# A change to a kernel

A Trainium2 kernel in raw Bass. Each change is traced through the code before it is run; then its result is given, and at the end why.

## The inputs

From the reference program:

~~~python
kernel_name = 'mk_flamingo_gated_d2_seqx_r4_6a84ba'
~~~

The reference program's inputs, by name, type and shape:

~~~text
x: float32 [16, 128, 256]
ctx_1024: float32 [16, 128, 256]
mask_BxSxS2_ff1: float32 [16, 128, 128]
g_xattn: float32 [2]
g_ffn: float32 [2]
L0_xattn_igate_w: float32 [8, 768]
L0_xattn_igate_b: float32 [8]
L0_xattn_fgate_w: float32 [8, 768]
L0_xattn_fgate_b: float32 [8]
L0_xattn_ln_scale: float32 [256]
L0_ffn_router_w: float32 [8, 256]
L0_ffn_expert_bias: float32 [8]
L0_ffn_w1: float32 [8, 512, 256]
L0_ffn_w3: float32 [8, 512, 256]
L0_ffn_w2: float32 [8, 256, 512]
L0_ffn_sw1: float32 [2, 512, 256]
L0_ffn_sw3: float32 [2, 512, 256]
L0_ffn_sw2: float32 [2, 256, 512]
L1_xattn_Wq: float32 [256, 256]
L1_xattn_bq: float32 [256]
L1_xattn_Wk: float32 [256, 256]
L1_xattn_bk: float32 [256]
L1_xattn_Wv: float32 [256, 256]
L1_xattn_bv: float32 [256]
L1_ffn_router_w: float32 [16, 256]
L1_ffn_correction_bias: float32 [16]
L1_ffn_gate_w: float32 [16, 256, 64]
L1_ffn_up_w: float32 [16, 256, 64]
L1_ffn_down_w: float32 [16, 64, 256]
L1_ffn_shared_gate_w: float32 [512, 256]
L1_ffn_shared_up_w: float32 [512, 256]
L1_ffn_shared_down_w: float32 [256, 512]
~~~

## The kernel

This version passes the check below. Parts that the changes do not touch are left out, as marked.

~~~python
from contextlib import ExitStack
import math
import numpy as np
import concourse.bass as bass
from concourse import mybir
F32 = mybir.dt.float32
F32R = mybir.dt.float32r
U32 = mybir.dt.uint32
I32 = mybir.dt.int32
ALU = mybir.AluOpType
ACT = mybir.ActivationFunctionType
AX = mybir.AxisListType
ds = bass.ds
B, S, D = 16, 128, 256
KT = D // 128
T = B * S
CH = 4
NCH = B // CH
# ... lines 19 to 33 left out
WN = 6 * HID
NT = 2 * T // 128 + E0 - 1
# ... lines 36 to 42 left out
def norm_transpose(nc, tag, X, XNT, cst, XN=None, halves=None, beside=None,
                   products=None):
    half = CH // 2
    with ExitStack() as ctx:
        sb = lambda n, s, d=F32: ctx.enter_context(nc.sbuf_tensor(tag + n, s, d))
        sem = lambda n: ctx.enter_context(nc.semaphore(tag + n))
# ... lines 49 to 53 left out
        xn = XN if XN is not None else sb("xn", [128, B, D])
# ... lines 55 to 59 left out
        block = ctx.enter_context(nc.Block())
        if beside is not None:
            @block.sync
            def _(sp):
                beside.sync(sp)
            @block.gpsimd
            def _(pool):
                beside.pool(pool)
        @block.vector
        def _(dve):
            def finish(c):
# ... lines 71 to 75 left out
                for s in range(c * CH, c * CH + half):
                    last = dve.tensor_scalar(xn[:, s, :], X[:, s, :], mean_var[:, s, 0:1], rstd[:, s:s + 1],
                                             ALU.subtract, ALU.mult)
                last.then_inc(xn_dve, 1)
            def low_halves(c):
                dve.wait_ge(hi_ready, c + 1)
                for k in range(KT):
                    last = dve.tensor_tensor(halves[1][:, k, c * 512:(c + 1) * 512], turned[c % 2][k][:],
                                             halves[0][:, k, c * 512:(c + 1) * 512].bitcast(F32), ALU.subtract)
                last.then_inc(turned_free, 1)
            for c in range(NCH + 1):
                if c < NCH:
                    for s in range(c * CH, (c + 1) * CH):
                        dve.bn_stats(stats[:, s, :], X[:, s, :])
# ... lines 90 to 95 left out
                if c >= 2 and halves is not None:
                    low_halves(c - 2)
            if halves is not None:
                low_halves(NCH - 1)
        @block.tensor
        def _(pe):
            if products is not None:
                products.before(pe)
            for c in range(NCH + 1):
                if c < NCH:
                    pe.wait_ge(xn_dve, c + 1)
                    pe.wait_ge(xn_act, c + 1)
                    if c >= 2:
                        pe.wait_ge(turned_free, c - 1)
                    for k in range(KT):
                        for j in range(CH):
                            last = pe.transpose(turned[c % 2][k][:, j * 128:(j + 1) * 128],
                                                xn[:, c * CH + j, k * 128:(k + 1) * 128], cst[:, C_ID:C_ID + 128])
                    last.then_inc(turned_ready, 1)
                if c >= 1 and products is not None:
                    pe.wait_ge(turned_free, c)
                    products.chunk(pe, c - 1)
        @block.scalar
        def _(act):
            def normalise(c):
                act.wait_ge(rstd_ready, c + 1)
                for s in range(c * CH + half, (c + 1) * CH):
                    last = act.activation(xn[:, s, :], X[:, s, :], ACT.Identity, bias=shift[:, s:s + 1],
                                          scale=rstd[:, s:s + 1])
                last.then_inc(xn_act, 1)
            def keep(c):
                act.wait_ge(turned_ready, c + 1)
                dst = XNT if halves is None else halves[0]
                for k in range(KT):
                    last = act.copy(dst[:, k, c * 512:(c + 1) * 512], turned[c % 2][k][:])
                last.then_inc(turned_free if halves is None else hi_ready, 1)
# ... lines 132 to 140 left out
class RouterLogits:
    def __init__(self, logits, halves, rw, rw_ready):
        self.logits, self.halves, self.rw, self.rw_ready = logits, halves, rw, rw_ready
    def before(self, pe):
        pe.wait_ge(self.rw_ready, 1)
    def chunk(self, pe, c):
        E = self.rw.shape[3]
        hi, lo = self.halves
        for s in range(c * CH, (c + 1) * CH):
            at = 2 * s * E
            for k in range(KT):
                tokens = slice(s * 128, (s + 1) * 128)
                pe.matmul(self.logits[:, at:at + 2 * E], hi[:, k, tokens], self.rw[:, :, k, :],
                          start=(s == 0 and k == 0), stop=False, skip_group_check=True)
                pe.matmul(self.logits[:, at:at + E], lo[:, k, tokens], self.rw[:, 0, k, :],
                          start=False, stop=(k == KT - 1), skip_group_check=True)
class GateProducts:
    def __init__(self, ctx, nc, gate_ps, XNT, ctxT, wg, loaded, blank, blank_ready, xg_dram, slots_blank):
        self.blank, self.blank_ready, self.xg_dram, self.slots_blank = blank, blank_ready, xg_dram, slots_blank
        self.gate_ps, self.XNT, self.ctxT, self.wg, self.loaded = gate_ps, XNT, ctxT, wg, loaded
        self.w_ctx = ctx.enter_context(nc.sbuf_tensor("wg_ctx", [128, KT, 16], F32))
        self.added = ctx.enter_context(nc.semaphore("wg_added"))
    def sync(self, sp):
        sp.wait_ge(self.blank_ready, 1)
        sp.dma_start(self.xg_dram.rearrange("(i p) d -> p i d", p=128), self.blank[:]).then_inc(self.slots_blank, 16)
    def pool(self, pool):
        pool.wait_ge(self.loaded, 16 * 4)
        pool.tensor_tensor(self.w_ctx[:], self.wg[:, KT:2 * KT], self.wg[:, 2 * KT:3 * KT], ALU.add
                           ).then_inc(self.added, 1)
# ... lines 170 to 179 left out
def gates(nc, gate_ps, cst, bg, AT, ET, m_dram):
    with ExitStack() as ctx:
        sb = lambda n, s, d=F32: ctx.enter_context(nc.sbuf_tensor("g_" + n, s, d))
        sem = lambda n: ctx.enter_context(nc.semaphore("g_" + n))
# ... lines 184 to 192 left out
        block = ctx.enter_context(nc.Block())
        @block.sync
        def _(sp):
            sp.wait_ge(max_ready, 1)
            sp.dma_start(m_dram, m_row[:]).then_inc(m_stored, 16)
            sp.wait_ge(m_stored, 16)
        @block.tensor
        def _(pe):
            pe.wait_ge(tok_ready, 1)
            for g in range(2):
                last = pe.transpose(row_ps[:, g * 128:(g + 1) * 128],
                                    gate_tok[:, g, :, :].rearrange("p s h -> p (s h)"), cst[:, C_ID:C_ID + 128])
            last.then_inc(row_ready, 1)
            pe.wait_ge(exp_ready, 1)
            pe.transpose(tok_ps[:, 0:128], a_row[:], cst[:, C_ID:C_ID + 128])
            pe.transpose(tok_ps[:, 128:256], e_row[:], cst[:, C_ID:C_ID + 128]).then_inc(back_ready, 1)
        @block.vector
        def _(dve):
            dve.memset(ones[:], 1.0)
            dve.tensor_tensor(gate_tok[:].rearrange("p g s h -> p s g h"),
                              gate_ps[:, 0:256].rearrange("p (s g h) -> p s g h", s=B, g=2),
                              bg[:].rearrange("p (o g h) -> p o g h", o=1, g=2).broadcast_to([128, B, 2, NH0]),
                              ALU.add).then_inc(tok_ready, 1)
# ... lines 216 to 224 left out
            dve.tensor_tensor_scan(cs[:], ones[:], logf[:], 0.0, ALU.mult, ALU.add)
# ... lines 226 to 230 left out
            dve.tensor_tensor(ml[:], cs[:], m_row[:], ALU.add)
# ... lines 232 to 234 left out
            dve.tensor_scalar(ET, tok_ps[:, 128:256], CELL_EPS * ROOT0, None, ALU.add)
        @block.scalar
        def _(act):
            act.wait_ge(abs_ready, 1)
            act.activation(ef[:], absf[:], ACT.Exp, scale=-1.0).then_inc(act_chain, 1)
            act.wait_ge(act_chain, 1)
            act.activation(lf[:], ef[:], ACT.Ln, bias=1.0).then_inc(ln_ready, 1)
            act.wait_ge(max_ready, 1)
            act.activation(e_row[:], ml[:], ACT.Exp, bias=cst[:, C_LNR:C_LNR + 1], scale=-1.0).then_inc(exp_ready, 1)
def cell(nc, X, XNT, ctxT_dram, ctx_dram, m_dram, cst, AT, ET, g_in, g_tanh, lns, ln_tanh,
         slots_blank):
    with ExitStack() as ctx:
        sb = lambda n, s, d=F32: ctx.enter_context(nc.sbuf_tensor("c_" + n, s, d))
        sem = lambda n: ctx.enter_context(nc.semaphore("c_" + n))
# ... lines 249 to 258 left out
        h = sb("h", [128, B, D])
# ... lines 260 to 270 left out
        block = ctx.enter_context(nc.Block())
# ... lines 272 to 282 left out
        after = lambda p, nth: (1 - p, nth + p)
# ... lines 284 to 286 left out
        def _(sp):
            def load(s, p, nth):
                wait(sp, expo_ready, s - 1)
                sp.dma_start(mrow[p][:].rearrange("p h t -> p (h t)"),
                             m_dram.rearrange("(b h) t -> b (h t)", b=B)[ds(s, 1)]
                             .broadcast_to([128, NH0 * 128])).then_inc(m_loaded[p], 16)
                wait(sp, score_ready, s - 1)
                sp.dma_start(keyT[p][:], ctxT_dram[:, :, tokens(s)]).then_inc(k_loaded[p], 16)
                wait(sp, v_ready, s - 1)
                sp.dma_start(val[p][:].rearrange("p h d -> p (h d)"),
                             ctx_dram[ds(s, 1)].rearrange("o p d -> (o p) d")).then_inc(v_loaded[p], 16)
            over(sp, load)
            sp.wait_ge(slots_blank, 16)
        @block.gpsimd
        def _(pool):
            for p in range(2):
                pool.memset(val1[p][:], 1.0)
            pool.drain()
            def prepare(s, p, nth):
                wait(pool, score_ready, s - 1)
                for k in range(KT):
                    last = pool.tensor_tensor(
                        qbd[p][:, k],
                        XNT[:, k, tokens(s)].rearrange("p (o t) -> p o t", o=1).broadcast_to([128, 4, 128]),
                        cst[:, C_BD0:C_BD0 + 4].rearrange("p (h o) -> p h o", o=1).broadcast_to([128, 4, 128]),
                        ALU.mult)
                last.then_inc(q_ready, 1)
                pool.wait_ge(v_loaded[p], nth * 16)
                wait(pool, pv_ready, s - 1)
                pool.tensor_tensor(val1[p][:, :, 0:DH0], val[p][:],
                                   cst[:, C_ONE:C_ONE + 1].rearrange("p (a b) -> p a b", a=1)
                                   .broadcast_to([128, NH0, DH0]), ALU.mult).then_inc(v_ready, 1)
            over(pool, prepare)
# ... lines 320 to 341 left out
        def _(act):
            act.activation(g_tanh[:], g_in[:], ACT.Tanh).then_inc(tanh_ready, 1)
            def decay(s, p, nth):
                act.wait_ge(expo_ready, s + 1)
                wait(act, cmat_ready, s - 1)
                act.activation(dmat[p][:], expo[p][:], ACT.Exp, scale=-1.0).then_inc(dmat_ready, 1)
            over(act, decay)
            act.wait_ge(hvar_ready, 1)
            act.activation(hstd[:], hmv[:, :, 1], ACT.Sqrt, bias=cst[:, C_EPS:C_EPS + 1]).then_inc(hstd_ready, 1)
        @block.vector
        def _(dve):
# ... lines 353 to 360 left out
            def finish(s, p):
# ... lines 362 to 367 left out
                dve.scalar_tensor_tensor(rsum[:], den[:], CELL_EPS * ROOT0, ET[:, ds(s * 8, 8)], ALU.add, ALU.max)
# ... lines 369 to 390 left out
            dve.tensor_scalar(ln_tanh[:], lns[:], g_tanh[:, 0:1], None, ALU.mult)
# ... lines 392 to 403 left out
            for s in range(B):
                dve.scalar_tensor_tensor(X[:, s, :], h[:, s, :], hrstd[:, s:s + 1], X[:, s, :], ALU.mult, ALU.add)
def attention(nc, X, XNT, ctxT_dram, mask_dram, w_dram, bq_dram, bv_dram, cst, tanh_col):
    HH = NH1 // 2
    with ExitStack() as ctx:
        sb = lambda n, s, d=F32: ctx.enter_context(nc.sbuf_tensor("a_" + n, s, d))
        sem = lambda n: ctx.enter_context(nc.semaphore("a_" + n))
        pb = lambda n: ctx.enter_context(nc.psum_tensor("a_" + n, [128, 512], F32))
        two = lambda f, n, *a: [f(f"{n}{p}", *a) for p in range(2)]
        w = sb("w", [128, 3, KT, D])
        bqk = sb("bqk", [128, 2, KT])
        bv = sb("bv", [128, D])
# ... lines 416 to 425 left out
        o_sb = sb("o_sb", [128, D])
# ... lines 427 to 437 left out
        block = ctx.enter_context(nc.Block())
# ... lines 439 to 453 left out
        def _(sp):
            sp.dma_start(w[:], w_dram.rearrange("w p k n -> p w k n")).then_inc(w_loaded, 16)
            sp.dma_start(bqk[:], bq_dram).then_inc(w_loaded, 16)
            sp.dma_start(bv[:], bv_dram.rearrange("(o n) -> o n", o=1).broadcast_to([128, D])).then_inc(w_loaded, 16)
            def load(s, p):
                wait(sp, proj_ready, 2 * s - 2)
                sp.dma_start(keyT[p][:], ctxT_dram[:, :, tokens(s)]).then_inc(k_loaded[p], 16)
                wait(sp, pen_ready, s - 1)
                sp.dma_start(msk[p][:], mask_dram[ds(s, 1)].rearrange("o q k -> (o q) k")).then_inc(m_loaded[p], 16)
            over(sp, load)
# ... lines 464 to 595 left out
        def _(dve):
            dve.wait_ge(w_loaded, 48)
            dve.wait_ge(ones_ready, 1)
            def keep_v(s, p):
                dve.wait_ge(proj_ready, 2 * s + 2)
                wait(dve, pv_ready, 4 * s - 4)
                dve.tensor_tensor(v1[p][:, :, 0:DH1], proj[:, 0:256].rearrange("p (h d) -> p h d", h=NH1),
                                  bv[:].rearrange("p (h d) -> p h d", h=NH1), ALU.add).then_inc(v_ready, 1)
            def soft(s, p, q):
# ... lines 605 to 609 left out
                for g in range(2):
                    last = dve.scalar_tensor_tensor(sc[p][q][:, 4 * g:4 * g + 4], rep(pen[p][:], 4), math.sqrt(DH1),
                                                    score[q][g][:].rearrange("p (h t) -> p h t", h=4),
                                                    ALU.mult, ALU.add)
                last.then_inc(score_free, 1)
                dve.drain()
                red = dve.tensor_reduce(mx[q][:], sc[p][q][:], AX.X, ALU.max)
# ... lines 617 to 621 left out
            def finish(s):
# ... lines 623 to 626 left out
                dve.tensor_scalar(rs2[:], rs[:], tanh_col, None, ALU.mult)
# ... lines 628 to 630 left out
                dve.drain()
                xs = X[:, ds(s, 1), :].rearrange("p o d -> p (o d)")
                dve.tensor_tensor(xs, xs, o_sb[:], ALU.add)
            def body(s, p):
                soft(s, p, 0)
                soft(s, p, 1)
                if not isinstance(s, int) or s < B - 1:
                    keep_v(s + 1, 1 - p)
                if not isinstance(s, int) or s > 0:
                    finish(s - 1)
            keep_v(0, 0)
            over(dve, body)
            finish(B - 1)
def top1(dve, src, oh, mx, rev, shape):
    bc = lambda a: a.rearrange("p g (k o) -> p g k o", o=1).broadcast_to(shape)
    dve.tensor_reduce(mx, src, AX.X, ALU.max)
    dve.drain()
    dve.tensor_tensor(oh, src, bc(mx), ALU.is_equal)
    dve.drain()
    dve.tensor_tensor(oh, oh, rev, ALU.mult)
    dve.drain()
    dve.tensor_reduce(mx, oh, AX.X, ALU.max)
# ... lines 653 to 659 stand in the diff
        eb = sb("eb", [128, E0])
        lg, oh0, oh1, l2 = (sb(n, [128, B, 1, E0]) for n in ("lg", "oh0", "oh1", "l2"))
        scratch, m1, m2, e2, w1 = (sb(n, [128, B, 1]) for n in ("scratch", "m1", "m2", "e2", "w1"))
        chosen, total, running, pos = (sb(n, [128, E0, B]) for n in ("chosen", "total", "running", "pos"))
        over = sb("over", [128, E0, B])
        ntile, tile_end, base = (sb(n, [128, E0]) for n in ("ntile", "tile_end", "base"))
        slot_f = sb("slot_f", [128, B, 2])
        ended = sb("ended", [1, NT, E0])
        expert_f, expert_c = sb("expert_f", [1, NT]), sb("expert_c", [1, NT])
        count_ps = ctx.enter_context(nc.psum_tensor("r0_count", [128, 512], F32))
        loaded, diff_ready, exp_ready = sem("loaded"), sem("diff_ready"), sem("exp_ready")
        chosen_ready, counts_ready = sem("chosen_ready"), sem("counts_ready")
        block = ctx.enter_context(nc.Block())
        @block.sync
# ... lines 674 to 683 stand in the diff
            flat = chosen[:].rearrange("p e s -> p (e s)")
            pe.matmul(count_ps[:, 0:128], cst[:, C_TRI:C_TRI + 128], flat, start=True, stop=True)
            pe.matmul(count_ps[:, 128:256], cst[:, C_ONES:C_ONES + 128], flat, start=True, stop=True
                      ).then_inc(counts_ready, 1)
        @block.scalar
        def _(act):
            act.wait_ge(diff_ready, 1)
            act.activation(e2[:], w1[:], ACT.Exp).then_inc(exp_ready, 1)
        @block.vector
        def _(dve):
            dve.wait_ge(loaded, 16)
            shape = [128, B, 1, E0]
            rev = cst[:, C_REV:C_REV + E0].rearrange("p (a b e) -> p a b e", a=1, b=1).broadcast_to(shape)
            flat = lambda a: a[:].rearrange("p s b e -> p (s b e)")
            parts = ps[:, 0:2 * B * E0].rearrange("p (s b e) -> p s b e", s=B, b=2)
            dve.tensor_copy(l2[:], parts[:, :, 1:2, :])
            dve.drain()
            dve.tensor_tensor(oh0[:], l2[:], parts[:, :, 0:1, :], ALU.add)
            dve.drain()
            dve.tensor_tensor(lg[:], oh0[:],
                              eb[:].rearrange("p (a b e) -> p a b e", a=1, b=1).broadcast_to(shape), ALU.add)
            dve.drain()
            dve.tensor_reduce(m1[:], lg[:], AX.X, ALU.max)
            top1(dve, lg[:], oh0[:], scratch[:], rev, shape)
            dve.scalar_tensor_tensor(flat(l2), flat(oh0), -BIG, flat(lg), ALU.mult, ALU.add)
            dve.drain()
            dve.tensor_reduce(m2[:], l2[:], AX.X, ALU.max)
            top1(dve, l2[:], oh1[:], scratch[:], rev, shape)
            dve.tensor_tensor(chosen[:].rearrange("p e s -> p s e"), oh0[:].rearrange("p s b e -> p s (b e)"),
                              oh1[:].rearrange("p s b e -> p s (b e)"), ALU.add).then_inc(chosen_ready, 1)
            dve.tensor_tensor(w1[:], m2[:], m1[:], ALU.subtract)
            dve.drain().then_inc(diff_ready, 1)
            dve.wait_ge(exp_ready, 1)
            dve.tensor_scalar(m1[:], e2[:], 1.0, None, ALU.add)
# ... lines 718 to 720 left out
            dve.tensor_scalar(slot_weight[:, :, 0:1], m2[:], tanh_col, None, ALU.mult)
            dve.drain()
            dve.tensor_tensor(slot_weight[:, :, 1:2], slot_weight[:, :, 0:1], e2[:], ALU.mult)
# ... lines 724 to 727 left out
            dve.tensor_tensor_scan(cols(running), cst[:, C_KEEP:C_KEEP + 128], cols(total), 0.0, ALU.mult, ALU.add)
# ... lines 729 to 733 left out
            dve.tensor_reduce(ntile[:], over[:], AX.X, ALU.add)
            dve.drain()
            dve.tensor_tensor_scan(tile_end[:], cst[:, C_ONES:C_ONES + E0], ntile[:], 0.0, ALU.mult, ALU.add)
# ... lines 737 to 740 left out
            dve.scalar_tensor_tensor(running[:], base[:].rearrange("p (e o) -> p e o", o=1).broadcast_to([128, E0, B]),
                                     128.0, running[:], ALU.mult, ALU.add)
            dve.drain()
            dve.tensor_tensor(cols(pos), count_ps[:, 0:128], cols(running), ALU.add)
# ... lines 745 to 749 left out
            for k, part in enumerate((total, over)):
                dve.tensor_reduce(slot_f[:, :, k:k + 1].rearrange("p s k -> p (s k)"), part[:].rearrange("p e s -> p s e"),
                                  AX.X, ALU.add)
# ... lines 753 to 756 left out
            dve.tensor_copy(slots[:], slot_f[:].rearrange("p s k -> p k s"))
            dve.tensor_reduce(expert_f[:], ended[:], AX.X, ALU.add)
# ... lines 759 to 761 left out
            dve.tensor_copy(tile_expert[:], expert_c[:])
def routed_tiles(nc, W, w_dram, first_late, xg_dram, y_dram, tile_expert, cst):
    with ExitStack() as ctx:
        sb = lambda n, s, d=F32: ctx.enter_context(nc.sbuf_tensor("t_" + n, s, d))
        sem = lambda n: ctx.enter_context(nc.semaphore("t_" + n))
        pb = lambda n: ctx.enter_context(nc.psum_tensor("t_" + n, [128, 512], F32))
        two = lambda f, n, *a: [f(f"{n}{p}", *a) for p in range(2)]
        x = two(sb, "x", [128, D + 1])
# ... lines 770 to 774 left out
        y = two(sb, "y", [128, D])
# ... lines 776 to 783 left out
        block = ctx.enter_context(nc.Block())
# ... lines 785 to 798 left out
        def _(sp):
            for e in range(first_late, E0):
                sp.dma_start(W[:, e, :], w_dram[NSH0 + e]).then_inc(w_loaded, 16)
            def load(i, p, nth):
                wait(sp, xt_ready, i - 1)
                wait(sp, dest_ready, i - 1)
                sp.dma_start(x[p][:], xg_dram[ds(i * 128, 128), :]).then_inc(x_loaded[p], 16)
            over(sp, load)
        @block.gpsimd
        def _(pool):
            def send(i, p, nth):
                pool.wait_ge(y_ready, i + 1)
                pool.sem_inc(sent, 1)
                pool.indirect_dma_start(y_dram, bass.IndirectOffsetOnAxis(ap=dest[p][:].bitcast(U32), axis=0), y[p][:],
                                        None).then_inc(y_stored[p], 16)
            over(pool, send)
            for p in range(2):
                pool.wait_ge(y_stored[p], 16 * ((NT + 1 - p) // 2))
        @block.tensor
        def _(pe):
# ... lines 819 to 825 left out
            def product(i, p, out, part, ready, e):
                if part == 0:
                    pe.wait_ge(xT_ready, i + 1)
                wait(pe, hid_ready, i - 1)
                for k in range(KT):
                    at = (part * KT + k) * HID
# ... lines 832 to 841 left out
            def down(i, p, e):
                pe.wait_ge(hidT_ready, i + 1)
                wait(pe, y_ready, i - 1)
                for h in range(HT):
                    at = 2 * KT * HID + h * D
                    last = pe.matmul(y_ps[p][:, 0:D], hidT[p][:, h], W[:, ds(e, 1), at:at + D],
                                     start=(h == 0), stop=(h == HT - 1))
                last.then_inc(down_ready, 1)
            expert = lambda i: pe.value_load(tile_expert[0:1, ds(i, 1)], min_val=0, max_val=E0 - 1)
# ... lines 851 to 869 left out
        def _(act):
            def body(i, p, nth):
                act.wait_ge(gate_ready, i + 1)
                wait(act, hid_ready, i - 1)
                act.activation(act_g[p][:], gate[p][:], ACT.Silu).then_inc(silu_ready, 1)
                act.wait_ge(ht_ready, i + 1)
                wait(act, down_ready, i - 1)
                act.copy(hidT[p][:].rearrange("p h t -> p (h t)"), h_turned[:]).then_inc(hidT_ready, 1)
            over(act, body)
        @block.vector
        def _(dve):
            def keep_x(i, p):
                dve.wait_ge(xt_ready, i + 1)
                wait(dve, up_ready, i - 1)
                dve.tensor_copy(xT[p][:].rearrange("p k t -> p (k t)"), x_turned[:, 0:D]).then_inc(xT_ready, 1)
                dve.tensor_copy(next_dest[p][:], x[p][:, D:D + 1].bitcast(I32)).then_inc(dest_ready, 1)
            def body(i, p, nth):
# ... lines 887 to 896 left out
                dve.tensor_scalar(y[p][:], y_ps[p][:, 0:D], 1.0, None, ALU.mult)
# ... lines 898 to 902 left out
def combine(nc, X, y_dram, slot_weight):
    with ExitStack() as ctx:
        picked = ctx.enter_context(nc.sbuf_tensor("m_picked", [128, 2, B, D], F32))
        loaded = [[ctx.enter_context(nc.semaphore(f"m_loaded{c}{k}")) for k in range(2)] for c in range(NCH)]
        block = ctx.enter_context(nc.Block())
        @block.sync
        def _(sp):
            rows = y_dram[0:2 * T, :].rearrange("(k s p) d -> p k s d", k=2, s=B)
            for c in range(NCH):
                for k in range(2):
                    part = slice(c * CH, (c + 1) * CH)
                    sp.dma_start(picked[:, k, part, :], rows[:, k, part, :]).then_inc(loaded[c][k], 16)
        @block.vector
        def _(dve):
            for c in range(NCH):
                for k in range(2):
                    dve.wait_ge(loaded[c][k], 16)
                    for s in range(c * CH, (c + 1) * CH):
                        dve.scalar_tensor_tensor(X[:, s, :], picked[:, k, s, :], slot_weight[:, s, k:k + 1],
                                                 X[:, s, :], ALU.mult, ALU.add)
                    dve.drain()
def route1(nc, ps, beside, bias_dram, cst, comb_dram):
    with ExitStack() as ctx:
        sb = lambda n, s, d=F32: ctx.enter_context(nc.sbuf_tensor("r1_" + n, s, d))
        sem = lambda n: ctx.enter_context(nc.semaphore("r1_" + n))
# ... lines 928 to 933 left out
        logits = sb("logits", [128, B, E1])
# ... lines 935 to 937 left out
        loaded, logits_ready, sig_ready, comb_ready = sem("loaded"), sem("logits_ready"), sem("sig_ready"), sem("comb_ready")
        turned_ready, combT_ready, stored = sem("turned_ready"), sem("combT_ready"), sem("stored")
        block = ctx.enter_context(nc.Block())
        @block.sync
        def _(sp):
            sp.dma_start(eb[:], bias_dram.rearrange("(o n) -> o n", o=1).broadcast_to([128, E1])).then_inc(loaded, 16)
            beside.sync(sp)
            sp.wait_ge(loaded, 16)
            sp.wait_ge(combT_ready, 1)
            sp.dma_start(comb_dram.rearrange("(x e) (s t) -> (e s) x t", x=2, s=B), combT[:]).then_inc(stored, 16)
            sp.wait_ge(stored, 16)
        @block.gpsimd
        def _(pool):
            beside.pool(pool)
        @block.tensor
        def _(pe):
            pe.wait_ge(comb_ready, 1)
            for x in range(2):
                last = pe.transpose(ps2[:, x * 128:(x + 1) * 128],
                                    comb[:, 8 * x:8 * x + 8, :].rearrange("p e s -> p (e s)"),
                                    cst[:, C_ID:C_ID + 128])
            last.then_inc(turned_ready, 1)
        @block.scalar
        def _(act):
            act.wait_ge(logits_ready, 1)
            act.activation(sg[:], logits[:], ACT.Sigmoid).then_inc(sig_ready, 1)
        @block.vector
        def _(dve):
            dve.wait_ge(loaded, 16)
            parts = ps[:].rearrange("p (s b e) -> p s b e", s=B, b=2)
            dve.tensor_copy(cur[:], parts[:, :, 1, :])
            dve.drain()
            dve.tensor_tensor(logits[:], cur[:], parts[:, :, 0, :], ALU.add).then_inc(logits_ready, 1)
# ... lines 971 to 973 left out
            flat = lambda a: a[:].rearrange("p s e -> p (s e)")
            gshape, wshape, groups = [128, B, G1, EPG], [128, B, 1, E1], [128, B, 1, G1]
            rev = lambda n, sh: cst[:, C_REV:C_REV + n].rearrange("p (a b e) -> p a b e", a=1, b=1).broadcast_to(sh)
            dve.tensor_tensor(sbias[:], sg[:], eb[:].rearrange("p (o e) -> p o e", o=1).broadcast_to([128, B, E1]),
                              ALU.add)
            dve.drain()
            dve.tensor_reduce(g1[:], in_groups(sbias), AX.X, ALU.max)
            top1(dve, in_groups(sbias), in_groups(oh), gtmp[:], rev(EPG, gshape), gshape)
            dve.scalar_tensor_tensor(flat(cur), flat(oh), -BIG, flat(sbias), ALU.mult, ALU.add)
            dve.drain()
            dve.tensor_reduce(g2[:], in_groups(cur), AX.X, ALU.max)
            dve.drain()
            dve.tensor_tensor(gs[:], g1[:], g2[:], ALU.add)
            dve.drain()
            top1(dve, whole(gs), whole(gsel), one[:], rev(G1, groups), groups)
            dve.scalar_tensor_tensor(flat(gs), flat(gsel), -BIG, flat(gs), ALU.mult, ALU.add)
            dve.drain()
            top1(dve, whole(gs), whole(goh), one[:], rev(G1, groups), groups)
            dve.tensor_tensor(gsel[:], gsel[:], goh[:], ALU.add)
# ... lines 993 to 995 left out
            dve.tensor_tensor(in_groups(cur), in_groups(sbias),
                              gs[:].rearrange("p s (g o) -> p s g o", o=1).broadcast_to(gshape), ALU.add)
# ... lines 998 to 1002 left out
            dve.drain()
            for s in range(B):
                dve.match_replace(oh[:, s, :], largest[:, s, :], cur[:, s, :], BIG)
            dve.drain()
            dve.scalar_tensor_tensor(in_groups(sel), in_groups(oh), BIG,
                                     gsel[:].rearrange("p s (g o) -> p s g o", o=1).broadcast_to(gshape),
                                     ALU.is_equal, ALU.mult)
            dve.drain()
            dve.tensor_tensor(sel[:], sel[:], sg[:], ALU.mult)
            dve.drain()
            dve.tensor_reduce(one[:], whole(sel), AX.X, ALU.add)
            dve.drain()
            dve.tensor_scalar(one2[:], one[:], 1e-20, None, ALU.add)
            dve.drain()
            dve.reciprocal(one[:], one2[:])
            dve.drain()
            dve.tensor_tensor(comb[:].rearrange("p e s -> p s e"), sel[:], one[:].broadcast_to([128, B, E1]),
                              ALU.mult).then_inc(comb_ready, 1)
            dve.wait_ge(turned_ready, 1)
            dve.tensor_copy(combT[:].rearrange("p x t -> p (x t)"), ps2[:, 0:256]).then_inc(combT_ready, 1)
class Split:
    def __init__(self, ctx, nc, tag, one):
        self.one = one
        self.jobs, self.issued, self.split = [], 0, 0
        self.loaded = [ctx.enter_context(nc.semaphore(f"{tag}_loaded{p}")) for p in range(2)]
        self.done = ctx.enter_context(nc.semaphore(tag + "_done"))
    def add(self, src, raw, hi, lo, slot, nth, after):
        self.jobs.append((src, raw, hi, lo, slot, nth, after))
    def part(self, jobs):
        return SplitPart(self, jobs)
class SplitPart:
    def __init__(self, split, jobs):
        self.split, self.jobs = split, jobs
    def sync(self, sp):
        for n in self.jobs:
            src, raw, hi, lo, slot, nth, after = self.split.jobs[n]
            if after:
                sp.wait_ge(self.split.done, after)
            sp.dma_start(raw, src).then_inc(self.split.loaded[slot], 16)
    def pool(self, pool):
        for n in self.jobs:
            src, raw, hi, lo, slot, nth, after = self.split.jobs[n]
            pool.wait_ge(self.split.loaded[slot], 16 * nth)
            pool.tensor_tensor(hi, raw, self.split.one.broadcast_to([128, raw.shape[1]]), ALU.mult)
            pool.drain()
            pool.tensor_tensor(lo, raw, hi.bitcast(F32), ALU.subtract).then_inc(self.split.done, 1)
class BesideShared:
    def __init__(self, ctx, nc, XN, W, w_dram, first_late, under_tokens, xg_dram, slots, home, slots_blank):
        self.home, self.slots_blank = home, slots_blank
        self.XN, self.W, self.w_dram, self.first_late, self.under_tokens = XN, W, w_dram, first_late, under_tokens
        self.xg_dram, self.slots = xg_dram, slots
        self.scattered = ctx.enter_context(nc.semaphore("e_scattered"))
        self.w_loaded = ctx.enter_context(nc.semaphore("e_w_loaded"))
    def pool(self, pool):
        pool.wait_ge(self.slots_blank, 16)
        for k in range(2):
            if k > 0:
                pool.wait_ge(self.scattered, 16 * k * B)
            pool.tensor_copy(self.XN[:, :, D:D + 1].bitcast(I32), self.home[:, k, :].rearrange("p (s o) -> p s o", o=1))
            pool.drain()
            for s in range(B):
                pool.indirect_dma_start(self.xg_dram, bass.IndirectOffsetOnAxis(ap=self.slots[:, k, s:s + 1], axis=0),
                                        self.XN[:, s, :], None).then_inc(self.scattered, 16)
        pool.wait_ge(self.scattered, 16 * 2 * B)
    def sync(self, sp):
        for e in range(self.under_tokens, self.first_late):
            sp.dma_start(self.W[:, e, :], self.w_dram[NSH0 + e]).then_inc(self.w_loaded, 16)
        sp.wait_ge(self.scattered, 16 * 2 * B)
        for e in range(self.under_tokens):
            sp.dma_start(self.W[:, e, :], self.w_dram[NSH0 + e]).then_inc(self.w_loaded, 16)
        sp.wait_ge(self.w_loaded, 16 * self.first_late)
def feed_forward(nc, tag, X, halves, whi, wlo, tanh_col, comb_dram, plain, extra=None):
# ... lines 1075 to 1077 left out
    with ExitStack() as ctx:
        sb = lambda n, s, d=F32: ctx.enter_context(nc.sbuf_tensor(tag + n, s, d))
        sem = lambda n: ctx.enter_context(nc.semaphore(tag + n))
        pb = lambda n: ctx.enter_context(nc.psum_tensor(tag + n, [128, 512], F32))
        xhi, xlo = halves
# ... lines 1083 to 1086 left out
        if comb_dram is not None:
# ... lines 1088 to 1094 left out
        if comb_dram is not None:
            cb_loaded, cb_used = [sem(f"cb_loaded{p}") for p in range(2)], [sem(f"cb_used{p}") for p in range(2)]
        block = ctx.enter_context(nc.Block())
        gate_cols = lambda k, ht: slice(k * HID + ht * 128, k * HID + (ht + 1) * 128)
        up_cols = lambda k, ht: slice((KT + k) * HID + ht * 128, (KT + k) * HID + (ht + 1) * 128)
        down_cols = lambda ht: slice(2 * KT * HID + ht * D, 2 * KT * HID + (ht + 1) * D)
# ... lines 1101 to 1103 left out
        if comb_dram is not None or extra is not None:
            @block.sync
            def _(sp):
                if comb_dram is not None:
                    with sp.Fori(0, NCH) as c:
                        for b in range(1, nblocks):
                            slot = b - 1
                            sp.wait_ge(cb_used[slot], c + 1)
                            for h in range(EPB // HT):
                                rows = comb_dram.rearrange("(b ht two) t -> b ht two t", b=nblocks - 1, two=2)[
                                    slot:slot + 1, :, h, ds(c * 512, 512)]
                                sp.dma_start(cb[slot][64 * h:64 * h + 64], rows.broadcast_to([64, HT, 512])
                                             ).then_inc(cb_loaded[slot], 16)
                if extra is not None:
                    extra.sync(sp)
        if extra is not None:
            @block.gpsimd
            def _(pool):
                extra.pool(pool)
        @block.tensor
        def _(pe):
# ... lines 1125 to 1134 left out
            def down(c, par, n):
# ... lines 1136 to 1138 left out
                for part, h, ready in ((0, hhi, hhi_ready), (1, hlo, hlo_ready)):
                    pe.wait_ge(ready, c * U + n + 1)
                    for j in range(CH):
                        for w in ((whi, wlo) if part == 0 else (whi,)):
                            first = n == 0 and part == 0 and w is whi and j % 2 == 0
                            last = pe.matmul(y[par][j // 2][:, (j % 2) * D:(j % 2 + 1) * D],
                                             h[q][:, j * 128:(j + 1) * 128], w[b][:, down_cols(ht)],
                                             start=first, stop=(n == U - 1 and part == 1), skip_group_check=True)
# ... lines 1147 to 1156 left out
        def _(act):
            def pair(c):
                for par in range(2):
                    for n in range(U):
                        q = n % 2
                        u = (c + par) * U + n
                        act.wait_ge(gu_ready, u + 1)
                        act.activation(act_g[q], gate[q][:], ACT.Silu).then_inc(silu_ready, 1)
                        act.wait_ge(hid_ready, u + 1)
                        act.wait_ge(h_used, u + 1)
                        act.copy(hhi[q][:], hid[q]).then_inc(hhi_ready, 1)
            over_pairs(act, pair)
        @block.vector
        def _(dve):
            dve.sem_inc(gu_free, 2)
            dve.sem_inc(y_free, 2)
            if comb_dram is not None:
                for p in range(2):
                    dve.sem_inc(cb_used[p], 1)
            def unit(c, n):
                b, ht, q = n // HT, n % HT, n % 2
                u = c * U + n
                if comb_dram is None or b == 0:
# ... lines 1180 to 1194 left out
            def finish(c, par):
                dve.wait_ge(h_used, (c + 1) * U + 2)
                for j in range(CH):
                    xs = X[:, ds(c * CH + j, 1), :].rearrange("p o d -> p (o d)")
                    last = dve.scalar_tensor_tensor(xs, y[par][j // 2][:, (j % 2) * D:(j % 2 + 1) * D], tanh_col, xs,
                                                    ALU.mult, ALU.add)
# ... lines 1201 to 1210 left out
def program(nc, x, ctx_in, ctxT, mask, consts, token_homes, slot_homes, g_xattn, g_ffn, wg, bg_i, bg_f, ln_scale, rw0, eb0, w0,
            wqkv, bqk, bv, rw1, eb1, w1, out):
    m_dram = nc.dram_tensor("m_rows", (128, 128), F32, kind="Internal").ap()
    xg_dram = nc.dram_tensor("slot_tokens", (NT * 128, D + 1), F32, kind="Internal").ap()
    y_dram = nc.dram_tensor("outputs", (2 * T + NT * 128, D), F32, kind="Internal").ap()
    comb_dram = nc.dram_tensor("comb_rows", (E1, T), F32, kind="Internal").ap()
    with ExitStack() as ctx:
        sb = lambda n, s, d=F32: ctx.enter_context(nc.sbuf_tensor(n, s, d))
        X = sb("X", [128, B, D])
        cst = sb("cst", [128, C_END])
        g_in = sb("g_in", [128, 4])
        g_tanh = sb("g_tanh", [128, 4])
        lns = sb("lns", [128, D])
        ln_tanh = sb("ln_tanh", [128, D])
        home = sb("home", [128, 2, B], I32)
        flat = lambda a: a.rearrange("p k e -> p (k e)")
        slots_blank = ctx.enter_context(nc.semaphore("p_slots_blank"))
        home_loaded = ctx.enter_context(nc.semaphore("p_home_loaded"))
        ctx0 = ctx.enter_context(ExitStack())
        sb0 = lambda n, s, d=F32: ctx0.enter_context(nc.sbuf_tensor(n, s, d))
        XNT, AT, ET = sb0("XNT0", [128, KT, T]), sb0("AT", [128, 128]), sb0("ET", [128, 128])
        ctxT_all, wg_sb, bg_sb = sb0("ctxT_all", [128, KT, T]), sb0("wg_sb", [128, 3 * KT, 16]), sb0("bg_sb", [128, 16])
        blank, slot_home = sb0("blank", [128, NT, D + 1]), sb0("slot_home", [128, NT], I32)
        blank_ready = ctx0.enter_context(nc.semaphore("p_blank_ready"))
        gates_loaded = ctx0.enter_context(nc.semaphore("p_gates_loaded"))
        with nc.semaphore("p_loaded") as loaded, nc.Block() as block:
            @block.gpsimd
            def _(pool):
                pool.memset(blank[:], 0.0)
                pool.wait_ge(home_loaded, 16)
                pool.drain()
                pool.tensor_copy(blank[:, :, D:D + 1].bitcast(I32), slot_home[:].rearrange("p (i o) -> p i o", o=1)
                                 ).then_inc(blank_ready, 1)
            @block.sync
            def _(sp):
                sp.dma_start(X[:], x.rearrange("b p d -> p b d")).then_inc(loaded, 16)
                sp.dma_start(cst[:], consts).then_inc(loaded, 16)
                row = lambda a, n: a.rearrange("(o n) -> o n", o=1).broadcast_to([128, n])
                sp.dma_start(g_in[:, 0:2], row(g_xattn, 2)).then_inc(loaded, 16)
                sp.dma_start(g_in[:, 2:4], row(g_ffn, 2)).then_inc(loaded, 16)
                sp.dma_start(lns[:], row(ln_scale, D)).then_inc(loaded, 16)
                sp.dma_start(wg_sb[:], wg).then_inc(gates_loaded, 16)
                sp.dma_start(bg_sb[:, 0:8], row(bg_i, 8)).then_inc(gates_loaded, 16)
                sp.dma_start(bg_sb[:, 8:16], row(bg_f, 8)).then_inc(gates_loaded, 16)
                sp.dma_start(ctxT_all[:], ctxT).then_inc(gates_loaded, 16)
                sp.dma_start(home[:], token_homes).then_inc(loaded, 16)
                sp.dma_start(slot_home[:], slot_homes).then_inc(home_loaded, 16)
                sp.wait_ge(loaded, 96)
        with nc.psum_tensor("gates", [128, 512], F32) as gate_ps:
            beside = GateProducts(ctx0, nc, gate_ps, XNT, ctxT_all, wg_sb, gates_loaded,
                                  blank, blank_ready, xg_dram, slots_blank)
            norm_transpose(nc, "n0_", X, XNT, cst, beside=beside, products=beside)
            gates(nc, gate_ps, cst, bg_sb, AT[:], ET[:], m_dram)
        cell(nc, X, XNT, ctxT, ctx_in, m_dram, cst, AT, ET, g_in, g_tanh, lns, ln_tanh, slots_blank)
        ctx0.close()
        with ExitStack() as ctx1:
            W = ctx1.enter_context(nc.sbuf_tensor("W", [128, E0, WN], F32))
            slots = ctx1.enter_context(nc.sbuf_tensor("slots", [128, 2, B], U32))
            slot_weight = ctx1.enter_context(nc.sbuf_tensor("slot_weight", [128, B, 2], F32))
            tile_expert = ctx1.enter_context(nc.sbuf_tensor("tile_expert", [1, NT], I32))
            under_tokens, first_late = 2, E0 - 1
            raw = [W[:, first_late - 1 - p, :] for p in range(2)]
            head = W[:, 0:under_tokens, :].rearrange("p e n -> p (e n)")
            XN = head[:, 0:B * (D + 1)].rearrange("p (s d) -> p s d", s=B)
            with ExitStack() as ctx2:
                half_of = lambda n, s: [ctx2.enter_context(nc.sbuf_tensor(f"{n}{h}", s, F32R)) for h in ("hi", "lo")]
                halves = half_of("x0", [128, KT, T])
                shared = [half_of(f"sw{b}", [128, WN]) for b in range(NSH0)]
                rw_raw = ctx2.enter_context(nc.sbuf_tensor("rw0_raw", [128, KT * E0], F32))
                rw = ctx2.enter_context(nc.sbuf_tensor("rw0_halves", [128, 2, KT, E0], F32R))
                split = Split(ctx2, nc, "s0", cst[:, C_ONE:C_ONE + 1])
                split.add(rw0.rearrange("p k e -> p (k e)"), rw_raw[:], flat(rw[:, 0]), flat(rw[:, 1]), 0, 1, 0)
                for b in range(NSH0):
# ... lines 1284 to 1292 stand in the diff
                             None, W[:, first_late, :], extra=beside)
            routed_tiles(nc, W, w0, first_late, xg_dram, y_dram, tile_expert, cst)
            combine(nc, X, y_dram, slot_weight)
        with nc.sbuf_tensor("XNT1", [128, KT, T], F32) as XNT:
            norm_transpose(nc, "n2_", X, XNT, cst)
            attention(nc, X, XNT, ctxT, mask, wqkv, bqk, bv, cst, g_tanh[:, 1:2])
        with ExitStack() as ctx2:
            half_of = lambda n, s: [ctx2.enter_context(nc.sbuf_tensor(f"{n}{h}", s, F32R)) for h in ("hi", "lo")]
            halves = half_of("x1", [128, KT, T])
            blocks = [half_of(f"ew{b}", [128, WN]) for b in range(NB1)]
            raw = ctx2.enter_context(nc.sbuf_tensor("raw1", [128, 2, WN], F32))
            rw_raw = ctx2.enter_context(nc.sbuf_tensor("rw1_raw", [128, KT * E1], F32))
            rw = ctx2.enter_context(nc.sbuf_tensor("rw1_halves", [128, 2, KT, E1], F32R))
            split = Split(ctx2, nc, "s1", cst[:, C_ONE:C_ONE + 1])
            split.add(rw1.rearrange("p k e -> p (k e)"), rw_raw[:], flat(rw[:, 0]), flat(rw[:, 1]), 0, 1, 0)
            for b in range(NB1):
# ... lines 1309 to 1317 stand in the diff
            @block.sync
            def _(sp):
                sp.dma_start(out.rearrange("b p d -> p b d"), X[:]).then_inc(stored, 16)
                sp.wait_ge(stored, 16)
def constants():
    c = np.zeros((128, C_END), np.float32)
    p = np.arange(128)
    c[:, C_ID:C_ID + 128] = np.eye(128)
    c[:, C_PEN:C_PEN + 128] = np.where(p[None, :] >= p[:, None], 0.0, BIG)
    c[:, C_BD0:C_BD0 + 4] = p[:, None] // DH0 == np.arange(4)
    c[:, C_BD1:C_BD1 + 8] = p[:, None] // DH1 == np.arange(8)
    c[:, C_REV:C_REV + 16] = 16 - np.arange(16)
    c[:, C_EPS] = LN_EPS
    c[:, C_ONE] = 1.0
    c[:, C_TRI:C_TRI + 128] = p[:, None] < p[None, :]
    c[:, C_ONES:C_ONES + 128] = 1.0
    c[:, C_KEEP:C_KEEP + 128] = p[None, :] % B != 0
    c[:, C_STEP:C_STEP + B] = 128 * np.arange(B)
    c[:, C_TILE:C_TILE + NT] = np.arange(NT)
    c[:, C_LNR] = math.log(ROOT0)
    return c
def kernel(**inputs):
# ... lines 1340 to 1350 left out
    w0 = [ffn_block(a["L0_ffn_sw1"][i].T, a["L0_ffn_sw3"][i].T, a["L0_ffn_sw2"][i].T) for i in range(NSH0)]
    w0 += [ffn_block(a["L0_ffn_w1"][i].T, a["L0_ffn_w3"][i].T, a["L0_ffn_w2"][i].T) for i in range(E0)]
    w1 = [ffn_block(a["L1_ffn_shared_gate_w"].T, a["L1_ffn_shared_up_w"].T, a["L1_ffn_shared_down_w"].T)]
    for b in range(NB1 - 1):
        e = slice(b * EPB, (b + 1) * EPB)
        w1.append(ffn_block(a["L1_ffn_gate_w"][e].transpose(1, 0, 2).reshape(D, HID),
                            a["L1_ffn_up_w"][e].transpose(1, 0, 2).reshape(D, HID),
                            a["L1_ffn_down_w"][e].reshape(HID, D)))
    wqkv = _np.stack([rows(a["L1_xattn_" + n].T) for n in ("Wq", "Wk", "Wv")])
    bqk = _np.stack([a["L1_xattn_" + n].reshape(KT, 128).T for n in ("bq", "bk")], axis=1)
    feeds = [
        ("x", a["x"]), ("ctx_in", ctx_in), ("ctxT", rows(ctx_in.reshape(T, D).T)), ("mask", a["mask_BxSxS2_ff1"]),
# ... lines 1363 to 1367 left out
        ("rw0", rows(a["L0_ffn_router_w"].T)), ("eb0", a["L0_ffn_expert_bias"]), ("w0", _np.stack(w0)),
        ("wqkv", wqkv), ("bqk", bqk), ("bv", a["L1_xattn_bv"]),
        ("rw1", rows(a["L1_ffn_router_w"].T)), ("eb1", a["L1_ffn_correction_bias"]), ("w1", _np.stack(w1)),
# ... lines 1371 to 1377 left out
    args.append(nc.dram_tensor("out_0_dram", (B, S, D), _mybir.dt.float32, kind="ExternalOutput").ap())
# ... lines 1379 to 1381 left out
~~~

## The check

Each version is built for the chip and then run in the instruction-level simulator with its race detector on. The run must end, and the outputs must be finite and agree with the reference within bounds. A version can fail by a data race, a semaphore race, a deadlock, NaN or inf, wrong values, a read of memory that it has not written, or a refusal by the build. The simulator fills memory that was never written with NaN and refuses most reads of bytes that still belong to an earlier tile.

## Change 1, to the kernel above

~~~diff
--- before.py
+++ after.py
@@ -653,7 +653,7 @@
     dve.drain()
     dve.tensor_tensor(oh, oh, bc(mx), ALU.is_equal)
     dve.drain()
-def route0(nc, ps, beside, bias_dram, cst, slots, slot_weight, tile_expert, tanh_col):
+def route0(nc, ps, bias_dram, cst, slots, slot_weight, tile_expert, tanh_col):
     with ExitStack() as ctx:
         sb = lambda n, s, d=F32: ctx.enter_context(nc.sbuf_tensor("r0_" + n, s, d))
         sem = lambda n: ctx.enter_context(nc.semaphore("r0_" + n))
@@ -674,10 +674,6 @@
         def _(sp):
             sp.dma_start(eb[:], bias_dram.rearrange("(o n) -> o n", o=1).broadcast_to([128, E0])).then_inc(loaded, 16)
             sp.wait_ge(loaded, 16)
-            beside.sync(sp)
-        @block.gpsimd
-        def _(pool):
-            beside.pool(pool)
         @block.tensor
         def _(pe):
             pe.wait_ge(chosen_ready, 1)
@@ -1284,9 +1280,9 @@
                     split.add(w0[b], raw[b], shared[b][0][:], shared[b][1][:], (b + 1) % 2, 1 + (b + 1) // 2, 0)
                 logits_bank = ctx2.enter_context(ExitStack())
                 logits = logits_bank.enter_context(nc.psum_tensor("logits0", [128, 512], F32))
-                norm_transpose(nc, "n1_", X, None, cst, XN[:, :, 0:D], halves, split.part([0, 1]),
+                norm_transpose(nc, "n1_", X, None, cst, XN[:, :, 0:D], halves, split.part([0, 1, 2]),
                                RouterLogits(logits, halves, rw, split.done))
-                route0(nc, logits, split.part([2]), eb0, cst, slots, slot_weight, tile_expert, g_tanh[:, 2:3])
+                route0(nc, logits, eb0, cst, slots, slot_weight, tile_expert, g_tanh[:, 2:3])
                 logits_bank.close()
                 beside = BesideShared(ctx2, nc, XN, W, w0, first_late, under_tokens, xg_dram, slots, home, slots_blank)
                 feed_forward(nc, "f0_", X, halves, [w[0] for w in shared], [w[1] for w in shared], g_tanh[:, 2:3],
@@ -1309,9 +1305,9 @@
                 split.add(w1[b], raw[:, b % 2, :], blocks[b][0][:], blocks[b][1][:], (b + 1) % 2, 1 + (b + 1) // 2,
                           b if b >= 2 else 0)
             with nc.psum_tensor("logits1", [128, 512], F32) as logits:
-                norm_transpose(nc, "n3_", X, None, cst, None, halves, split.part([0, 1]),
+                norm_transpose(nc, "n3_", X, None, cst, None, halves, split.part([0, 1, 2]),
                                RouterLogits(logits, halves, rw, split.done))
-                route1(nc, logits, split.part([2, 3]), eb1, cst, comb_dram)
+                route1(nc, logits, split.part([3]), eb1, cst, comb_dram)
             feed_forward(nc, "f1_", X, halves, [w[0] for w in blocks], [w[1] for w in blocks], g_tanh[:, 3:4],
                          comb_dram, raw[:].rearrange("p r n -> p (r n)"))
         with nc.semaphore("stored") as stored, nc.Block() as block:
~~~

### Trace

1. The diff, hunk by hunk.
 - `route0` signature: the `beside` parameter goes.
 - `route0` body: `beside.sync(sp)` and the whole gpsimd function with `beside.pool(pool)` go. The SP function keeps the `eb` load and `sp.wait_ge(loaded, 16)`.
 - Layer 0 caller: `norm_transpose` "n1_" gets `split.part([0, 1, 2])` instead of `[0, 1]`; the `route0` call drops `split.part([2])`. Touched: semaphores `s0_loaded0`, `s0_loaded1`, `s0_done`; buffers `rw_raw`, `raw[0]`, `raw[1]`, `shared`.
 - Layer 1 caller: "n3_" gets `[0, 1, 2]`; `route1` gets `[3]` instead of `[2, 3]`. Touched: `s1_loaded0`, `s1_loaded1`, `s1_done`, the two slots of `raw1`, `blocks`.

2. Signature against call. New call: `route0(nc, logits, eb0, cst, slots, slot_weight, tile_expert, g_tanh[:, 2:3])`, eight arguments. New parameters: `nc, ps, bias_dram, cst, slots, slot_weight, tile_expert, tanh_col`, eight in the same order. No printed line of `route0` names `beside` after the change. This closes by count.

3. Waits inside `route0` once the Pool function is gone. PE waits `chosen_ready` and increments `counts_ready`; ACT waits `diff_ready` and increments `exp_ready`; DVE waits `loaded`, which SP's `eb` DMA raises by 16. The removed lines waited on and incremented only `split.loaded` and `split.done`. No remaining printed wait in `route0` loses its incrementer.

4. The job table, layer 0. `split.add(rw0..., 0, 1, 0)` makes job 0: slot 0, nth 1, after 0. The loop adds slot `(b + 1) % 2`, nth `1 + (b + 1) // 2`, after 0.
 - Job 1 (b=0): source `w0[0]`, destination `raw[0]`, slot 1, nth 1, after 0.
 - Job 2 (b=1): source `w0[1]`, destination `raw[1]`, slot 0, nth 2, after 0.
 Jobs 0 and 2 therefore count on the same semaphore, `s0_loaded0`.

5. SP in the new "n1_" block, trip by trip. `SplitPart.sync` does `if after: sp.wait_ge(self.split.done, after)` and then `sp.dma_start(raw, src).then_inc(self.split.loaded[slot], 16)`.
 - n=0: after is 0, so no wait; DMA into `rw_raw`, `s0_loaded0` += 16.
 - n=1: no wait; DMA into `raw[0]`, `s0_loaded1` += 16.
 - n=2: no wait; DMA into `raw[1]`, `s0_loaded0` += 16.
 All three are issued back to back, and nothing keeps job 2's DMA behind job 0's completion.

6. Pool in the same block. `pool.wait_ge(self.split.loaded[slot], 16 * nth)`.
 - n=0: waits `s0_loaded0` >= 16, then reads `rw_raw`.
 - n=1: waits `s0_loaded1` >= 16, then reads `raw[0]`.
 - n=2: waits `s0_loaded0` >= 32, then reads `raw[1]`.
 Question: can the n=0 wait be met by job 2's increments? The Trainium skill's DMA page says a transfer runs on up to 16 engines, each posting its own +1, and that HWDGE's issuing sequencer writes any unused 16 − k at once. It warns that with two DMAs in flight on one semaphore, a threshold meant for the earlier can pass before that one has landed. Here, for example, 12 increments from job 0 and 4 from job 2 give 16 while part of `rw_raw` is missing.

7. Does issue order on SP's one queue rescue it? The same page says that completion is not FIFO per issuing engine, and that nothing orders DMAs across the 16 engines. Job 0 is much the smaller transfer (`KT * E0` columns against `WN`), which makes the bad interleaving unlikely in time, but size is not an ordering. The value 16 on `s0_loaded0` does not identify job 0. The suspicion does not close.

8. What ordered these DMAs before. Job 2 was issued by `beside.sync(sp)` in `route0`, a later block, after `sp.wait_ge(loaded, 16)` on that block's own `eb` load. Job 0's wait sat in Pool's function of the "n1_" block, and PE's `pe.wait_ge(self.rw_ready, 1)` in that block also needs job 0's split. So `s0_loaded0` stood at 16 before its second producer started. The move removes exactly that separation.

9. Layer 1. Job 0: slot 0, nth 1, after 0. Job 1 (b=0): slot 1, nth 1, after 0. Job 2 (b=1): slot 0, nth 2, after 0. Job 3 (b=2): slot 1, nth 2, and `b if b >= 2 else 0` gives after 2. In "n3_", SP now issues jobs 0, 1 and 2 with no wait, and jobs 0 and 2 share `s1_loaded0`. It is the same fault a second time. Job 3 stays in `route1` and waits `s1_done` >= 2, reached after job 1's split has released `raw[:, 0, :]`; that reuse is sound.

10. Memory overlap in layer 0. `raw` is `W[:, first_late - 1 - p, :]`, that is `E0 - 2` and `E0 - 3`. `XN` lies in `head`, experts 0 and 1. `count_ps[:, 0:128]` is matched with `chosen` of `[E0, B]`, so `E0 * 16` is 128 and `E0` is 8; the raw slices are experts 6 and 5. DVE and ACT writing `XN` under job 2's DMA touch other bytes. The DMA destinations are disjoint too: `rw_raw`, `W[:, 6]`, `W[:, 5]`. This closes with no data overlap. In layer 1 `raw[:, 0]` and `raw[:, 1]` are distinct slots.

11. Users of the moved results. `feed_forward` reads `shared[1]` in a block two later than its new writer, and its SP overwrites `W[:, 2:7]` there; moving job 2 earlier only lengthens that distance. `s0_done` rises 1, 2, 3 from Pool alone, in order, and PE waits for 1, which only job 0's subtraction can supply. PE's wait is sound as a wait; the data beneath it depends on the ambiguous one of step 6.

12. Deadlock check. SP has no wait among jobs 0 to 2; `s0_loaded0` totals 32 and `s0_loaded1` 16, matching Pool's thresholds of 16, 16 and 32. Pool never waits on PE, DVE or ACT inside this path. Every wait can be met.

13. Operands and space. The Pool operations and DMAs are the same ones as before, SBUF only, with no new buffer. No refusal follows from the printed lines.

14. Weighing. The one fault found is in the first block changed: Pool's `wait_ge(s0_loaded0, 16)` can be met by a mixture of job 0's and job 2's increments, because both DMAs are in flight. A stale read of `rw_raw` is only its possible consequence and needs an unlucky schedule, whereas the ambiguity of the count stands on every schedule, and "n3_" repeats it. The forecast is a semaphore race, reported at `s0_loaded0` in "n1_".

Verdict before the run: it fails with a semaphore race (chance of passing: 6 in 100).

### Result

The version failed with a semaphore race.

~~~text
SemaphoreRace: Pool (I-1090) waits for semaphore $140 s0_loaded0 >= 16, which can be met by SP (I-1084) (incremented it to 16) and also by SP (I-1086) (incremented it to 32): on hardware the wait may pass after either.
~~~

## Trying a fix

Step 6 found this fault: Pool's wait for `s0_loaded0` >= 16 (I-1090) belongs to job 0, but SP's I-1084 (job 0) and I-1086 (job 2, to 32) can both feed it. Step 9 names its twin on `s1_loaded0`. Job 2 must be issued after Pool's first wait.

~~~diff
--- before.py
+++ after.py
@@ -1278,5 +1278,5 @@
                 split.add(rw0.rearrange("p k e -> p (k e)"), rw_raw[:], flat(rw[:, 0]), flat(rw[:, 1]), 0, 1, 0)
                 for b in range(NSH0):
-                    split.add(w0[b], raw[b], shared[b][0][:], shared[b][1][:], (b + 1) % 2, 1 + (b + 1) // 2, 0)
+                    split.add(w0[b], raw[b], shared[b][0][:], shared[b][1][:], (b + 1) % 2, 1 + (b + 1) // 2, b)
                 logits_bank = ctx2.enter_context(ExitStack())
                 logits = logits_bank.enter_context(nc.psum_tensor("logits0", [128, 512], F32))
@@ -1304,5 +1304,5 @@
             for b in range(NB1):
                 split.add(w1[b], raw[:, b % 2, :], blocks[b][0][:], blocks[b][1][:], (b + 1) % 2, 1 + (b + 1) // 2,
-                          b if b >= 2 else 0)
+                          b)
             with nc.psum_tensor("logits1", [128, 512], F32) as logits:
                 norm_transpose(nc, "n3_", X, None, cst, None, halves, split.part([0, 1, 2]),
~~~

Job 2 now waits in SP for done >= 1, which Pool raises only after its wait on job 0, so the increment to 32 is ordered behind that wait in both layers. Jobs 0 and 1 keep after 0, and job 3 keeps 2. Pool needs nothing from job 2 to reach done 1, so no cycle forms. Later Pool increments follow the counted one. The remaining risk is a second fault hidden in left-out lines, which looks small. Chance of passing: 93 in 100.

The patched version passed the check.

The run confirms that the patched version passes; it was not run on a chip. The patch cures the fault: job 2's load starts only after `done` reaches 1, and all of the move stays. It gives up the overlap of that load with job 0's load and split. The try's "must" is too strict: order after Pool's first wait, or after the completion of job 0's load, would do, and so would a semaphore of its own for job 2. No run tested the layer 1 hunk alone, so the need for it rests on the code. The printed jobs show no other pair of loads on one semaphore that lacks this order.

## Why change 1 failed

The deciding rule is in the Trainium skill's DMA page: with two DMAs in flight on one semaphore, the threshold can pass before the first has landed. A DMA's increment that a wait for another DMA does not count is safe only when it is ordered after that wait or after the increments that the wait counted.

In the passing kernel job 2 was issued in `route0`, a later block, after Pool's first wait in "n1_". A chip could let Pool read stale `rw_raw`; not run.

The trace in hindsight. The forecast was right. Steps 6 and 7 decided it, and both hold: the first finds the shared count, the second rules out queue order. Step 8 rested on blocks following one another, so that Pool's wait in "n1_" ends before `route0` issues job 2; the printed code does not spell out that join. Step 3 could not see the `route0` lines left out. The second fault, step 9's shared `s1_loaded0` in "n3_", follows from the code, but no message shows it: the one message stops at the first. The patched version lacks both, since job 2 waits for `done` >= 1 in either layer.

To carry over. When DMA jobs move into an earlier block, list the semaphore of each load now issued without a wait: two of them on one counter make the smaller threshold ambiguous, whatever their issue order, unless the later load is ordered after the wait for that threshold or after the increments that the wait counts.
